# A change to a kernel

A Trainium2 kernel in raw Bass. Each change is traced through the code before it is run; then its result is given, and at the end why.

## The inputs

From the reference program:

~~~python
kernel_name = 'mk_vit_tower_d2_tok_img768_r4_0a89f5'
~~~

The reference program's inputs, by name, type and shape:

~~~text
x: float32 [8, 64, 112, 112]
L0_tok_W: float32 [192, 576]
L0_tok_b: float32 [192]
L0_attn_W_qkv: float32 [192, 576]
L0_attn_W_proj: float32 [192, 192]
L0_attn_b_proj: float32 [192]
L0_attn_temp: float32 [8, 1, 1]
L0_ffn_fc1_w: float32 [768, 192]
L0_ffn_fc1_b: float32 [768]
L0_ffn_fc2_w: float32 [192, 768]
L0_ffn_fc2_b: float32 [192]
L0_ffn_gate_pair: float32 [6, 2, 192]
L0_ffn_atom_in_w: float32 [5, 768, 192]
L0_ffn_atom_in_b: float32 [5, 768]
L0_ffn_atom_out_w: float32 [5, 192, 768]
L0_ffn_atom_out_b: float32 [5, 192]
L0_ffn_balance_bias: float32 [6, 2]
L1_attn_Wq: float32 [192, 192]
L1_attn_Wk: float32 [192, 192]
L1_attn_Wv: float32 [192, 192]
L1_attn_Wu: float32 [192, 192]
L1_attn_Wg: float32 [36, 192]
L1_attn_Wo: float32 [192, 192]
L1_attn_prior_mu: float32 [1, 1, 12, 16]
L1_attn_prior_log_tau: float32 [1, 1, 12, 1]
L1_ffn_ln_w: float32 [192]
L1_ffn_w_router: float32 [192, 16]
L1_ffn_wi: float32 [16, 192, 768]
L1_ffn_wo: float32 [16, 768, 192]
~~~

## The kernel

This version passes the check below. Parts that the changes do not touch are left out, as marked.

~~~python
from contextlib import ExitStack
import numpy as np
import concourse.bass as bass
from concourse import mybir
ALU = mybir.AluOpType
ACT = mybir.ActivationFunctionType
AX = mybir.AxisListType
F32 = mybir.dt.float32
U32 = mybir.dt.uint32
B, CIN, IMG = 8, 64, 112
D = 192
DH = D // 2
OUTW = IMG // 2
T = 2 * OUTW
L = OUTW * OUTW
NC = L // T
NQ = NC // 4
# ... lines 18 to 26 left out
E, CAP = 16, 64
EP = 32
RN, SD, MEAN, PROB = D, D + 1, D + 2, D + 3
ROW = D + 4
TPASS = 4
FAR = float(1 << 20)
NEG = -1.0e30
STAGE_COLUMNS = 10624
# ... lines 35 to 40 stand in the diff
    "mixing": "gram gk prodk prodq t1sb mix att0 norm0",
    "hidden": "hid",
# ... lines 43 to 70 left out
        self.sem, self.names, self.at = sem, names.split(), 0
    def mark(self, instruction, name):
        assert self.names[self.at % len(self.names)] == name, (name, self.names, self.at)
        instruction.then_inc(self.sem, 1)
        self.at += 1
    def value(self, done, name):
        return done * len(self.names) + self.names.index(name) + 1
def build_tower(nc, xin, packed, out, rows, wi, wo_e, nb=B):
    where, total = pack_columns()
    ctx = ExitStack()
    with ctx:
# ... lines 82 to 86 left out
        PS = ctx.enter_context(nc.psum_tensor("PS", [128, 8, 512], F32))
# ... lines 88 to 90 left out
        def bank(k, p, n):
            return PS[0:p, k, 0:n]
# ... lines 93 to 98 left out
        halves = {n: w(n).rearrange("p (k n) -> p k n", k=2)
                  for n in ("wq0", "wk0", "wvT", "wproj", "fc1", "wqkv", "wug", "wo", "router", "atom_in")}
        fc2 = w("fc2").rearrange("p (k n) -> p k n", k=FT)
        ident, tri, ones, zeros = w("ident"), w("tri"), w("ones"), w("zeros")
        cos = w("cos").rearrange("p (c d) -> p c d", d=HD // 2)
        sin = w("sin").rearrange("p (c d) -> p c d", d=HD // 2)
        eps_ln, eps_rms = w("eps")[:, 0:1], w("eps")[:, 1:2]
        U = sb("U", [128, STAGE_COLUMNS])
# ... lines 107 to 119 left out
        hx = h[:, :, 0:D]
        hold_c = sb("hc", [128, NC * D])
        hc = hold_c[0:T, :].rearrange("p (c n) -> p c n", c=NC)
        xs = sb("xs", [128, 2, PLANES, SLAB * OUTW])
        xg = sb("xg", [T, 4, D])
        xh = sb("xh", [T, 4, D])
        xT = sb("xT", [DH, 2, 4, T])
# ... lines 127 to 130 left out
        mv = [sb(f"mv{n}", [T, NC, 2]) for n in range(4)]
        rs = [sb(f"rs{n}", [T, NC]) for n in range(4)]
# ... lines 133 to 188 left out
        qT = stage("qT", [128, 3, 3, T])
        kT = stage("kT", [128, 3, T])
# ... lines 191 to 196 stand in the diff
        prio = stage("prio", [T, E, NC])
        rtmp = stage("rtmp", [T, E, NC])
# ... lines 199 to 201 left out
        rn = sb("rn", [T, NC])
# ... lines 203 to 225 left out
        S = {n: sem(n) for n in (
            "held packed_in atoms_in piece_in x_in0 x_in1 leads_given slots_kept "
            "conv_done conv_out xg_ready gram_read xh_ready turned xt_ready mix_done bias_in att_rsum h1_ready "
            "fc1_done gelu_done patches_done h2_ready ug_done ug_out gates_kept before_kept us_done uprod_done s_kept "
            "qk_done v_done rope_done qk_ready v_out squared rn_ready c_ready v3_ready kt_done qt_done kt_out qt_out "
            "s_done s_out st_done st_out o_done o_out osum_ready osq_out ovar osd_out oln_ready "
# ... lines 232 to 255 left out
        dT = Steps(sem("vector_stats4"), "stat agg keep")
# ... lines 257 to 259 left out
        dI = Steps(sem("vector_rms"), "mean sq ms rn keep")
        dQ = Steps(sem("vector_rstd4"), "one_sd rstd")
        aQ = Steps(sem("scalar_sd4"), "sd")
        aI = Steps(sem("scalar_rms"), "rms")
# ... lines 264 to 272 left out
        def ch(t, i, c, n=1):
            return t[:, bass.ds(4 * i + c, n)]
        def one(ap):
            return ap.rearrange("p a n -> p (a n)")
# ... lines 277 to 281 left out
        def hold(eng):
            eng.sem_inc(S["held"], 1)
# ... lines 284 to 359 left out
        def _(pe):
# ... lines 361 to 423 left out
            def chain_mirror(b):
                pe.wait_ge(dB.sem, dB.value(b, "g1"))
                pB.mark(tr(bank(2, DH, DH), gram[:, 0, DH:D], ident[0:DH, 0:DH]), "mirror")
            def chain_products(b):
                pe.wait_ge(dB.sem, dB.value(b, "g2"))
                for bk, name in ((4, "wk0"), (5, "wq0")):
                    for n in range(2):
                        for k in range(2):
                            m = mm(PS[0:DH, bk, n * D:(n + 1) * D], gram[:, k, n * DH:(n + 1) * DH],
                                   halves[name][:, k, :], start=k == 0, stop=k == 1)
                pB.mark(m, "gw")
            def chain_logits(b):
                pe.wait_ge(dB.sem, dB.value(b, "pq"))
                for n in range(2):
                    for k in range(2):
                        mm(PS[0:DH, 2, n * DH:(n + 1) * DH], halves["wq0"][:, k, n * DH:(n + 1) * DH],
                           gk[:, k, n * DH:(n + 1) * DH], start=k == 0, stop=k == 1)
                for k in range(2):
                    mm(bank(3, DH, D), ones[0:DH, 0:DH], prodk[:, k, :], start=k == 0, stop=k == 1)
                for n in range(2):
                    for k in range(2):
                        m = mm(PS[0:DH, 3, D + n:D + n + 1], prodq[:, k, n * DH:(n + 1) * DH], ones[0:DH, 0:1],
                               start=k == 0, stop=k == 1)
                pB.mark(m, "qk")
# ... lines 448 to 453 left out
            def chain_mixing(b):
                pe.wait_ge(dB.sem, dB.value(b, "t1"))
                for n in range(2):
                    for k in range(2):
# ... lines 458 to 463 stand in the diff
                    chain_products(b)
                    chain_logits(b)
# ... lines 466 to 469 left out
                def stage_c(i, more):
                    q = b * (TPASS * NQ) + i
                    g = b * NQ + i
                    for p in range(2):
                        pe.wait_ge(S["xt_ready"], 2 * q + p + 3)
                        pe.wait_ge(S["h1_ready"], 2 * g + p + 1)
                        tile_pair(p, 6 + p, xT, mix, D).then_inc(S["mix_done"], 1)
                        if more:
                            turn(q + 1, p)
                def route_sums():
                    pe.wait_ge(dR.sem, dR.value(after, "onehot"))
                    flat = onehot[:, :, :].rearrange("p e c -> p (e c)")
                    mm(bank(2, T, E * NC), tri, flat, start=True, stop=True)
# ... lines 483 to 494 stand in the diff
                    hold(pe)
                    for k in range(2):
                        m = tr(PS[0:DH, 5, k * NCLS:(k + 1) * NCLS], xc[:, k * DH:(k + 1) * DH],
# ... lines 498 to 615 left out
            def back(b, more):
# ... lines 617 to 648 left out
                def turn_part(c, n, bk):
                    for k in range(3):
                        t = tr(PS[:, bk, k * T:(k + 1) * T],
                               qk[:, c, n * HL + 4 * k:n * HL + 4 * k + 4, :].rearrange("p h d -> p (h d)"),
# ... lines 653 to 673 stand in the diff
                    if c == 0:
                        pe.wait_ge(S["v_out"], 2 * g + 1)
# ... lines 676 to 680 left out
                def turn_queries(i, c, routed=False):
                    g = b * NQ + i
                    if c and routed:
                        pe.wait_ge(S["rt_xt"], 2 * (g - 2) + c - 1)
# ... lines 685 to 688 left out
                def turn_outputs(i, p, last=False):
                    g = b * NQ + i
                    pe.wait_ge(S["oln_ready"], 2 * g + p + 1)
                    if p:
                        pe.wait_ge(S["ot_out"], 2 * g + 1)
                    else:
                        pe.wait_ge(*((S["o_out"], 4 * g + 5) if last else (S["qt_out"], 4 * g + 5)))
                    for j in range(2):
                        for k in range(2):
                            m = tr(PS[0:DH, 1, (2 * k + j) * T:(2 * k + j + 1) * T],
                                   osum[:, 2 * p + j, k * DH:(k + 1) * DH], ident[0:T, 0:T])
                    m.then_inc(S["ot_done"], 1)
                def project_outputs(i, p, last=False):
                    g = b * NQ + i
                    pe.wait_ge(S["ot_out"], 2 * g + p + 1)
                    if not last and p == 0:
                        pe.wait_ge(S["v_out"], 2 * g + 4)
                    tile_pair(p, p, oT, halves["wo"], D).then_inc(S["wo_done"], 1)
# ... lines 707 to 721 left out
                def new_state(i, c):
                    g = b * NQ + i
                    pe.wait_ge(S["v3_ready"], 4 * g + c + 5)
                    pe.wait_ge(S["st_out"], 4 * g + c + 1)
                    for k in range(3):
                        for j in range(4):
                            m = mm(PS[32 * j:32 * j + 32, 7, k * 3 * HD:(k + 1) * 3 * HD],
                                   qk[:, c, HL + 4 * k + j, :],
                                   v3[:, c, 4 * k + j, :, :].rearrange("p j d -> p (j d)"),
                                   start=False, stop=False, skip_group_check=True)
                    m.then_inc(S["st_done"], 1)
# ... lines 733 to 752 left out
                def outputs(i, c):
                    g = b * NQ + i
                    for j in range(4):
                        pe.wait_ge(S["s_out"], 16 * g + 4 * c + j + 1)
                        for k in range(3):
                            n = 4 * k + j
                            for at in range(0, T, 32):
                                to = min(at + 32, T)
# ... lines 761 to 769 left out
                def stage_h(i, first=False, last=False, routed=False):
# ... lines 771 to 787 left out
                    for c in range(1, 4):
# ... lines 789 to 794 left out
                        else:
                            if not last:
                                pe.wait_ge(S["qt_out"], 4 * (b * NQ + i) + 4)
                                if routed:
                                    pe.wait_ge(S["lg_out"], b * NQ + i)
                                turn_pair(i + 1, 0)
# ... lines 801 to 807 stand in the diff
                    outputs(i, 3)
                for p in range(2):
                    turn_pair(0, p)
                stage_h(0, first=True)
                stage_h(1)
# ... lines 813 to 840 stand in the diff
            with pe.Fori(0, nb - 1) as b:
# ... lines 842 to 847 stand in the diff
            pR.mark(mm(bank(3, T, E * NC), ones[0:T, 0:T], flat, start=True, stop=True), "sums")
            with pe.Fori(0, NQ) as i:
                fill(nb - 1, i)
# ... lines 851 to 889 left out
        def _(act):
            A = nc.scalar.activation
# ... lines 892 to 898 left out
            def pair_out(q, p, bk):
                act.wait_ge(S["turned"], 2 * q + p + 3)
                A(xT[:, :, 2 * p:2 * p + 2, :], bank(bk, DH, 4 * T).rearrange("p (k c t) -> p k c t", k=2, c=2),
                  ACT.Copy).then_inc(S["xt_ready"], 1)
# ... lines 903 to 905 left out
            def residual(b, i):
                for p in range(2):
                    act.wait_ge(S["res_ready"], 2 * (b * NQ + i) + p + 1)
                    for c in (2 * p, 2 * p + 1):
                        row = one(ch(h, i, c))
                        m = A(hs[:, c, :], row[:, 0:D], ACT.Identity, scale=row[:, SD:SD + 1],
                              bias=row[:, MEAN:MEAN + 1])
                    m.then_inc(S["xs_ready"], 1)
            def conv_deviation(b, i):
# ... lines 915 to 920 stand in the diff
            def chain_exp(b):
# ... lines 922 to 925 left out
            def route_exp(b):
                act.wait_ge(dR.sem, dR.value(b, "shift"))
                aR.mark(A(rtmp[:, :, :], rtmp[:, :, :], ACT.Exp), "exp")
            def front(b, after=None):
# ... lines 930 to 932 left out
                def first_normal(i, p):
# ... lines 934 to 936 left out
                    for c in (2 * p, 2 * p + 1):
                        m = A(xh[:, c, :], one(ch(hc, i, c)), ACT.Identity, scale=ch(rs[0], i, c),
                              bias=ch(nbias0, i, c))
# ... lines 940 to 947 stand in the diff
                def mixed(i):
# ... lines 949 to 959 stand in the diff
                act.wait_ge(dC.sem, dC.value(b * NQ, "keep"))
                deviations(1, aR2, slice(0, 4), "sd0")
                xt_out(b * (TPASS * NQ) + NQ)
                act.wait_ge(dC.sem, dC.value(b * NQ + NQ - 1, "keep"))
                deviations(1, aR2, slice(4, NC), "sd")
                def gelus(i):
                    g = b * NQ + i
                    act.wait_ge(S["patches_done"], 2 * g + 2)
                    for f in range(FT):
                        act.wait_ge(S["fc1_done"], FT * g + f + 1)
                        A(hid[:, f, :, :].rearrange("p c t -> p (c t)"), PS[:, 2 + f % 4, 0:4 * T], ACT.Gelu,
                          bias=w("fc1_b")[:, f:f + 1]).then_inc(S["gelu_done"], 1)
# ... lines 972 to 1002 left out
                act.wait_ge(dD.sem, dD.value(b * NQ + NQ - 1, "keep"))
                deviations(2, aR3, slice(4, NC), "sd")
                def ug_to_sbuf(i, more):
# ... lines 1006 to 1009 left out
                    for p in range(2):
                        act.wait_ge(S["ug_done"], 2 * g + p + 1)
                        A(ug[:, 2 * p:2 * p + 2, :], bank(2 + p, T, 2 * GU).rearrange("p (c n) -> p c n", c=2),
                          ACT.Copy).then_inc(S["ug_out"], 1)
# ... lines 1014 to 1020 left out
                aG.mark(A(gates[:, :, :], gates[:, :, :], ACT.Sigmoid), "gates")
                aG.mark(A(state[:, 0, :, :, :], spread(zeros[:, 0:9 * HD].rearrange("p (k d) -> p k d", k=3), 2, 4),
                          ACT.Copy),
# ... lines 1024 to 1046 stand in the diff
                        act.wait_ge(S["rt_turned"], 2 * (b * NQ + behind) + 2)
                        act.wait_ge(S["x_kept"], b * NQ + behind + 2)
                        hold(act)
                    for p in range(2):
                        act.wait_ge(S["turned"], 2 * q + p + 1)
                        hold(act)
                        for c in (2 * p, 2 * p + 1):
                            m = A(xh[:, c, :], one(ch(hx, i, c)), ACT.Identity, scale=ch(rs[2], i, c),
                                  bias=ch(nbias, i, c))
                        m.then_inc(S["xh_ready"], 1)
                def v_out(i, p):
                    g = b * NQ + i
                    act.wait_ge(S["v3_ready"], 4 * g + 4)
                    act.wait_ge(S["v_done"], 2 * g + p + 1)
                    A(vs[:, 2 * p:2 * p + 2, :], bank((6, 0)[p], T, 2 * D).rearrange("p (c n) -> p c n", c=2),
                      ACT.Copy).then_inc(S["v_out"], 1)
                def square(i, c):
                    g = b * NQ + i
                    act.wait_ge(S["qk_ready"], 4 * g + c + 5)
                    A(rope1[:, c, :, :], qk[:, c, :, 0:HD], ACT.Square).then_inc(S["squared"], 1)
                def roots(i, p):
                    act.wait_ge(dH.sem, dH.value(b * NQ + i, f"ss{p}"))
                    A(nrm[:, 2 * p:2 * p + 2, :], nrm[:, 2 * p:2 * p + 2, :], ACT.Sqrt).then_inc(S["rn_ready"], 1)
# ... lines 1070 to 1077 left out
                def state_out(i, c):
                    act.wait_ge(S["st_done"], 4 * (b * NQ + i) + c + 5)
                    for j in range(4):
                        lanes = slice(32 * j, 32 * j + 32)
                        m = A(state[lanes, (c + 1) % 2, :, j, :],
                              PS[lanes, 7, 0:9 * HD].rearrange("p (k d) -> p k d", k=3), ACT.Copy)
                    m.then_inc(S["st_out"], 1)
# ... lines 1085 to 1091 left out
                def outputs_turned(i, p, bk):
                    act.wait_ge(S["ot_done"], 2 * (b * NQ + i) + p + 1)
                    A(oT[:, :, 2 * p:2 * p + 2, :], bank(bk, DH, 4 * T).rearrange("p (k c t) -> p k c t", k=2, c=2),
                      ACT.Copy).then_inc(S["ot_out"], 1)
                def stage_h(i, first=False, last=False, routed=False):
# ... lines 1097 to 1134 left out
                    state_out(i, 2)
                    if routed:
# ... lines 1137 to 1147 stand in the diff
                normal(0)
                for p in range(2):
                    pair_out(b * (TPASS * NQ) + 3 * NQ, p, 6)
                stage_h(0, first=True)
                stage_h(1)
# ... lines 1153 to 1177 stand in the diff
            with act.Fori(0, nb - 1) as b:
# ... lines 1179 to 1184 stand in the diff
            def rows_turned(e):
                act.wait_ge(S["moe_turned"], e + 1)
# ... lines 1187 to 1190 left out
            def hidden(e):
                act.wait_ge(S["moe_o"], 2 * e + 3)
                for f in (0, 2, 4):
                    act.wait_ge(S["moe_f"], 6 * e + f + 7)
                    A(mh[:, f, :], PS[:, 2 + f % 4, :], ACT.Relu).then_inc(S["moe_ra"], 1)
# ... lines 1196 to 1201 left out
        def _(dve):
            tt, ts, stt = nc.vector.tensor_tensor, nc.vector.tensor_scalar, nc.vector.scalar_tensor_tensor
            red, cp = nc.vector.tensor_reduce, nc.vector.tensor_copy
            def settle(steps, done, name):
                dve.wait_ge(steps.sem, steps.value(done, name))
# ... lines 1207 to 1293 left out
            def conv_normal(b, i):
                g = b * NQ + i
                dve.wait_ge(aA.sem, aA.value(g, "sd"))
# ... lines 1297 to 1314 left out
                    conv_normal(0, i)
            def chain_gram(b):
# ... lines 1317 to 1325 stand in the diff
                dB.mark(tt(prodk[:, :, :], gw[0], halves["wk0"], ALU.mult), "pk")
                dB.mark(tt(prodq[:, :, :], gw[1], halves["wq0"], ALU.mult), "pq")
            def chain_logits(b):
# ... lines 1329 to 1340 left out
            def chain_softmax(b):
# ... lines 1342 to 1344 left out
                nc.vector.reciprocal(rsum[:, :], rsum[:, :]).then_inc(S["att_rsum"], 1)
                dve.wait_ge(S["att_rsum"], b + 1)
                dB.mark(tt(att0[:, :, :], att0[:, :, :], spread(rsum[:, :], 2, DH), ALU.mult), "att")
            def chain_projected(b):
                dve.wait_ge(pB.sem, pB.value(b, "t1"))
                dB.mark(cp(t1sb[:, :, :], bank(2, DH, 2 * D).rearrange("p (k n) -> p k n", k=2)), "t1")
# ... lines 1351 to 1356 stand in the diff
                dR.mark(tt(lg[:, :, :], lg[:, :, :], spread(rn[:, :], 1, E), ALU.mult), "scale")
                settle(dR, b, "scale")
# ... lines 1359 to 1369 left out
            def route_prob(b):
                dve.wait_ge(aR.sem, aR.value(b, "exp"))
                dR.mark(red(prob[:, :], rtmp[:, :, :].rearrange("p e c -> p c e"), AX.X, ALU.add), "psum")
                settle(dR, b, "psum")
                dR.mark(nc.vector.reciprocal(prob[:, :], prob[:, :]), "prob")
                settle(dR, b, "prob")
                dR.mark(tt(prs[:, :], prob[:, :], rn[:, :], ALU.mult), "prs")
                dR.mark(cp(h[:, :, PROB], prob[:, :]), "keepp")
            def route_order(b):
                dve.wait_ge(pR.sem, pR.value(b, "sums"))
                flat = [t[:, :, :].rearrange("p e c -> p (e c)") for t in (prio, rtmp, onehot)]
                dR.mark(nc.vector.tensor_tensor_scan(flat[0], w("reset")[:, 0:E * NC], bank(3, T, E * NC), 0.0,
                                                     ALU.mult, ALU.add), "scan")
                settle(dR, b, "scan")
                dR.mark(tt(flat[0], flat[0], bank(3, T, E * NC), ALU.subtract), "excl")
                settle(dR, b, "excl")
                dR.mark(tt(flat[0], flat[0], bank(2, T, E * NC), ALU.add), "prio")
            def route_places(b):
# ... lines 1388 to 1397 left out
                dR.mark(ts(posx[:, :], posx[:, :], w("poff")[:, bass.ds(b, 1)], None, ALU.add), "posx")
                settle(dR, b, "posx")
# ... lines 1400 to 1412 stand in the diff
                        dve.wait_ge(S["bias_in"], 2 * NQ * b + i + 1)
                        dve.wait_ge(S["mix_done"], 2 * g + p + 3)
                        add_pair(i, p, 6 + p, x=hc, to=hc).then_inc(S["h1_ready"], 1)
                    prepare_next()
                    dve.wait_ge(S["h1_ready"], 2 * g + 4)
                    stats(dC, g, i, 1, x=hc)
# ... lines 1419 to 1421 left out
                def first_normal():
                    dve.wait_ge(S["h1_ready"], 2 * NQ * b + 2 * NQ + 2)
                    dve.wait_ge(aR2.sem, aR2.value(b, "sd0"))
                    dR2.mark(nc.vector.reciprocal(rs[1][:, 0:4], rs[1][:, 0:4]), "rstd0")
                    settle(dR2, b, "rstd0")
                    dE.mark(cp(cres[:, :], h_class), "h")
# ... lines 1428 to 1442 stand in the diff
                def patches(b, after):
                    def next_quad(i):
                        normalise(b * (TPASS * NQ) + NQ + i + 1, i + 1, 1, x=hc)
                    def fed(i, amid=lambda: None, more_picks=True):
# ... lines 1447 to 1450 left out
                        for p in range(2):
                            dve.wait_ge(S["bias_in"], 2 * NQ * b + NQ + i + 1)
                            dve.wait_ge(S["patches_done"], 2 * g + p + 3)
                            add_pair(i, p, 6 + p, x=hc).then_inc(S["h2_ready"], 1)
# ... lines 1455 to 1461 left out
                    if after is not None:
                        route_places(after)
                        dve.wait_ge(S["x_kept"], NQ * after + NQ + 1)
# ... lines 1465 to 1546 left out
                    dve.wait_ge(aR3.sem, aR3.value(b, "sd"))
# ... lines 1548 to 1571 left out
            def back(b, more):
# ... lines 1573 to 1668 left out
                def deviation(i, p):
                    pair = slice(2 * p, 2 * p + 2)
                    dve.wait_ge(S["osd_out"], 2 * (b * NQ + i) + p + 1)
                    dL.mark(nc.vector.reciprocal(ost[:, pair, :], ost[:, pair, :]), f"rec{p}")
                def projected(i, p):
                    g = b * NQ + i
# ... lines 1675 to 1697 stand in the diff
                    stats(dT, g, i, 3)
                def stage_h(i, first=False, last=False, behind=False):
                    if behind:
                        dve.wait_ge(S["turned"], 2 * (b * (TPASS * NQ) + 3 * NQ + i) + 4)
# ... lines 1702 to 1728 left out
                    weigh(i, 1, last)
                    masked(i, 3)
# ... lines 1731 to 1785 stand in the diff
            route_places(nb - 1)
            dve.wait_ge(S["x_kept"], NQ * nb + 1)
            with dve.Fori(0, NQ) as i:
                picks(nb - 1, i)
                unrouted(nb - 1, i)
                dve.wait_ge(S["slots_done"], 4 * (NQ * (nb - 1) + i) + 8)
                slots_sum(nb - 1)
            dve.wait_ge(S["slots_kept"], NQ * nb + 1)
# ... lines 1794 to 1799 left out
            cp(sidx[:, :, :], empty[:, :, :].rearrange("p b e -> p e b")).then_inc(S["index_ready"], 1)
# ... lines 1801 to 1807 left out
            def expert(e, k2, s, first=False, more=True):
                dve.wait_ge(S["moe_o"], 2 * e + 3)
                for f in (1, 3, 5):
                    dve.wait_ge(S["moe_f"], 6 * e + f + 7)
                    ts(mh[:, f, :], PS[:, 2 + f % 4, :], 0.0, None, ALU.max).then_inc(S["moe_rd"], 1)
# ... lines 1813 to 1836 left out
        def _(pool):
            tt, ts, cp = nc.gpsimd.tensor_tensor, nc.gpsimd.tensor_scalar, nc.gpsimd.tensor_copy
            pool.wait_ge(S["packed_in"], 16)
            give_leads(pool, gates_kept=1, v3_ready=4, qk_ready=4, slots_done=4)
            def add_bias(b, i, ready, name, x):
                pool.wait_ge(S["xh_ready"], ready)
                tt(ch(x, i, 0, 4), ch(x, i, 0, 4), spread(w(name), 1, 4), ALU.add).then_inc(S["bias_in"], 1)
            def scaled(b, i):
                for p in range(2):
                    pool.wait_ge(S["res_ready"], 2 * (b * NQ + i) + p + 1)
# ... lines 1847 to 1857 stand in the diff
                    add_bias(b, i, 2 * (b * (TPASS * NQ) + NQ + i) + 2, "fc2_b", hc)
                pool.wait_ge(dR3.sem, dR3.value(b, "agg"))
                hold(pool)
# ... lines 1861 to 1863 left out
                cp(usum[0:1, 0, :], taumu[0:1]).then_inc(S["before_kept"], 1)
                with pool.Fori(0, NQ) as i:
# ... lines 1866 to 1873 left out
                    cp(ch(gates, i, 0, 4), ug[:, :, D:GU]).then_inc(S["gates_kept"], 1)
                def rotated(i, c):
                    g = b * NQ + i
                    pool.wait_ge(S["rope_done"], 4 * g + c + 1)
                    pool.wait_ge(S["st_done"], 4 * g + c + 1)
# ... lines 1879 to 1944 left out
            image(0)
# ... lines 1946 to 1951 stand in the diff
            pool.wait_ge(S["rows_written"], 16 * NQ * nb + 16)
            pool.wait_ge(S["out_written"], 16 * NQ * nb + 16)
            def gather(e, s, n, first=False):
                if not first:
                    pool.wait_ge(S["moe_y"], 2 * e)
                cp(gi[s][:, :], gidx[:, bass.ds(e, 1), :].rearrange("p a b -> p (a b)")).then_inc(S["gi_ready"], 1)
# ... lines 1958 to 1963 left out
            def scatter(e, k2, s, first=False):
                if not first:
                    pool.wait_ge(S[f"scattered{s}"], 64 * k2)
                cp(si[s][:, :], sidx[:, bass.ds(e, 1), :].rearrange("p a b -> p (a b)")).then_inc(S["si_ready"], 1)
# ... lines 1968 to 2038 left out
        "router": _ktiles(np.pad(a["L1_ffn_w_router"], ((0, 0), (0, EP - E))), DH),
# ... lines 2040 to 2077 left out
~~~

## The check

Each version is built for the chip and then run in the instruction-level simulator with its race detector on. The run must end, and the outputs must be finite and agree with the reference within bounds. A version can fail by a data race, a semaphore race, a deadlock, NaN or inf, wrong values, a read of memory that it has not written, or a refusal by the build. The simulator fills memory that was never written with NaN and refuses most reads of bytes that still belong to an earlier tile.

## Change 1, to the kernel above

~~~diff
--- before.py
+++ after.py
@@ -35,6 +35,7 @@
 STARTS = {"class": 2692, "sums": 2692, "route": 2692, "kept": 5228, "logits": 10176}
 PIECE = 15
 PIECE_AT = 7728
+XR_AT = 6528
 GRAM_AT = 144
 GROUPS = {
     "attend": "att o3 vs osum v3 qT kT",
@@ -191,6 +192,7 @@
         state = sb("state", [128, 2, 3, 4, 3 * HD])
         ost = sb("ost", [T, 4, HL])
         oT = xT
+        xR = U[0:DH, XR_AT:XR_AT + 2 * 4 * T].rearrange("p (k c t) -> p k c t", k=2, c=4)
         osq = U[0:T, o3_at + 3 * HL * 3 * HD:o3_at + 3 * HL * 3 * HD + 2 * D].rearrange("p (c n) -> p c n", c=2)
         lg = stage("lg", [T, E, NC])
         onehot = stage("onehot", [T, E, NC])
@@ -458,6 +460,25 @@
                         m = mm(PS[0:DH, 3, n * D:(n + 1) * D], halves["wvT"][:, k, n * DH:(n + 1) * DH],
                                t1sb[:, k, :], start=k == 0, stop=k == 1)
                 pB.mark(m, "mix")
+            def router_turn(b, n, p, bk, x):
+                pe.wait_ge(S["rt_xh"], 2 * (b * NQ + n) + p + 1)
+                for j in range(2):
+                    for k in range(2):
+                        t = tr(PS[0:DH, bk, (2 * k + j) * T:(2 * k + j + 1) * T],
+                               x[:, 2 * p + j, k * DH:(k + 1) * DH], ident[0:T, 0:T])
+                t.then_inc(S["rt_turned"], 1)
+            def router_logits(b, n, bk, x):
+                pe.wait_ge(S["rt_xt"], 2 * (b * NQ + n) + 2)
+                for c in range(4):
+                    for k in range(2):
+                        m = mm(PS[0:T, bk, 4 * T + c * E:4 * T + (c + 1) * E], x[:, k, c, :], halves["router"][:, k, 0:E],
+                               start=k == 0, stop=k == 1)
+                m.then_inc(S["lg_done"], 1)
+            def last_turned(b):
+                for p in range(2):
+                    router_turn(b, NQ - 1, p, 4 + p, xg)
+            def last_logits(b):
+                router_logits(b, NQ - 1, 4, xR)
             def front(b, after=None):
                 if after is None:
                     chain_mirror(b)
@@ -483,12 +504,14 @@
                     pR.mark(mm(bank(3, T, E * NC), ones[0:T, 0:T], flat, start=True, stop=True), "sums")
                 for p in range(2):
                     turn(b * (TPASS * NQ), p)
-                stage_c(0, True)
-                if after is not None:
-                    route_sums()
-                with pe.Fori(1, NQ - 1) as i:
-                    stage_c(i, True)
-                stage_c(NQ - 1, False)
+                for i in range(NQ):
+                    stage_c(i, i < NQ - 1)
+                    if after is not None and i == 1:
+                        last_turned(after)
+                    if after is not None and i == 2:
+                        last_logits(after)
+                    if after is not None and i == 4:
+                        route_sums()
                 def class_turned():
                     pe.wait_ge(dE.sem, dE.value(b, "xc"))
                     pe.wait_ge(S["gelu_done"], FT * NQ * b + 4)
@@ -653,21 +676,9 @@
                                ident[0:T, 0:T])
                     return t
                 def turn_routed(n, p):
-                    g = b * NQ + n
-                    pe.wait_ge(S["rt_xh"], 2 * g + p + 1)
-                    for j in range(2):
-                        for k in range(2):
-                            t = tr(PS[0:DH, 6, (2 * k + j) * T:(2 * k + j + 1) * T],
-                                   xh[:, 2 * p + j, k * DH:(k + 1) * DH], ident[0:T, 0:T])
-                    t.then_inc(S["rt_turned"], 1)
-                def logits(n):
-                    g = b * NQ + n
-                    pe.wait_ge(S["rt_xt"], 2 * g + 2)
-                    for c in range(4):
-                        for k in range(2):
-                            m = mm(PS[0:T, 6, 4 * T + c * E:4 * T + (c + 1) * E], xT[:, k, c, :], halves["router"][:, k, 0:E],
-                                   start=k == 0, stop=k == 1)
-                    m.then_inc(S["lg_done"], 1)
+                    router_turn(b, n, p, 6, xh)
+                def logits(n, x=xT):
+                    router_logits(b, n, 6, x)
                 def turn_keys(i, c):
                     g = b * NQ + i
                     pe.wait_ge(S["qk_ready"], 4 * g + c + 5)
@@ -801,7 +812,11 @@
                             if more:
                                 gram_behind(i)
                         outputs(i, c - 1)
-                        new_state(i, c)
+                        if last and c == 3:
+                            pe.wait_ge(S["v3_ready"], 4 * (b * NQ + i) + 8)
+                            pe.sem_inc(S["st_done"], 1)
+                        else:
+                            new_state(i, c)
                     if not last:
                         turn_pair(i + 1, 1)
                     carried(i, 3, last)
@@ -813,28 +828,23 @@
                 with pe.Fori(2, NQ - 1) as i:
                     stage_h(i, routed=True)
                 stage_h(NQ - 1, last=True, routed=True)
+                if more:
+                    chain_mirror(b + 1)
                 pe.wait_ge(S["lg_out"], b * NQ + NQ - 1)
                 turn_routed(NQ - 2, 0)
+                if more:
+                    chain_products(b + 1)
                 pe.wait_ge(S["rt_xt"], 2 * (b * NQ + NQ - 2) + 1)
                 turn_routed(NQ - 2, 1)
-                logits(NQ - 2)
                 turn_outputs(NQ - 1, 0, last=True)
-                if more:
-                    chain_mirror(b + 1)
-                    chain_products(b + 1)
-                turn_outputs(NQ - 1, 1, last=True)
-                project_outputs(NQ - 1, 0, last=True)
+                logits(NQ - 2, xR)
                 if more:
                     chain_logits(b + 1)
+                project_outputs(NQ - 1, 0, last=True)
+                turn_outputs(NQ - 1, 1, last=True)
                 project_outputs(NQ - 1, 1, last=True)
-                pe.wait_ge(S["lg_out"], b * NQ + NQ)
-                turn_routed(NQ - 1, 0)
-                pe.wait_ge(S["rt_xt"], 2 * (b * NQ + NQ - 1) + 1)
-                turn_routed(NQ - 1, 1)
                 if more:
                     chain_projected(b + 1)
-                logits(NQ - 1)
-                if more:
                     chain_mixing(b + 1)
             conv_stage()
             front(0)
@@ -842,6 +852,8 @@
                 back(b, more=True)
                 front(b + 1, after=b)
             back(nb - 1, more=False)
+            last_turned(nb - 1)
+            last_logits(nb - 1)
             pe.wait_ge(dR.sem, dR.value(nb - 1, "onehot"))
             flat = onehot[:, :, :].rearrange("p e c -> p (e c)")
             mm(bank(2, T, E * NC), tri, flat, start=True, stop=True)
@@ -915,6 +927,32 @@
                 act.wait_ge(dA.sem, dA.value(b * NQ + i, "keep"))
                 hold(act)
                 aA.mark(A(ch(rs[0], i, 0, 4), ch(mv[0], i, 0, 4)[:, :, 1], ACT.Sqrt, bias=eps_ln[0:T]), "sd")
+            def router_deviation(b, n):
+                act.wait_ge(dT.sem, dT.value(b * NQ + n, "keep"))
+                hold(act)
+                aQ.mark(A(ch(rs[3], n, 0, 4), ch(mv[3], n, 0, 4)[:, :, 1], ACT.Sqrt, bias=eps_ln[0:T]), "sd")
+            def router_rows(b, n, x):
+                act.wait_ge(S["rt_xh"], 2 * (b * NQ + n) + 2)
+                hold(act)
+                A(ch(hx, n, 0, 4), x[:, :, :], ACT.Copy).then_inc(S["x_kept"], 1)
+            def router_turned(b, n, p, bk, to):
+                act.wait_ge(S["rt_turned"], 2 * (b * NQ + n) + p + 1)
+                A(to[:, :, 2 * p:2 * p + 2, :], bank(bk, DH, 4 * T).rearrange("p (k c t) -> p k c t", k=2, c=2),
+                  ACT.Copy).then_inc(S["rt_xt"], 1)
+            def router_kept(b, n, bk):
+                act.wait_ge(S["lg_done"], b * NQ + n + 1)
+                hold(act)
+                A(lg[:, :, bass.ds(4 * n, 4)].rearrange("p e c -> p c e"),
+                  PS[0:T, bk, 4 * T:4 * T + 4 * E].rearrange("p (c e) -> p c e", c=4), ACT.Copy)\
+                    .then_inc(S["lg_out"], 1)
+            def last_turned(b):
+                for p in range(2):
+                    router_turned(b, NQ - 1, p, 4 + p, xR)
+                router_rows(b, NQ - 1, xg)
+            def last_kept(b):
+                router_kept(b, NQ - 1, 4)
+                act.wait_ge(dI.sem, dI.value(b, "ms"))
+                aI.mark(A(rn[:, :], rn[:, :], ACT.Sqrt, bias=eps_rms[0:T]), "rms")
             def chain_norm(b):
                 act.wait_ge(pB.sem, pB.value(b, "qk"))
                 aB.mark(A(norm0[:, :], bank(3, DH, D + 2), ACT.Sqrt), "norm")
@@ -940,8 +978,8 @@
                     m.then_inc(S["xh_ready"], 1)
                 act.wait_ge(dA.sem, dA.value(b * NQ + NQ - 1, "nbias"))
                 if after is not None:
-                    act.wait_ge(S["rt_turned"], 2 * NQ * b)
-                    act.wait_ge(S["x_kept"], NQ * b + 1)
+                    act.wait_ge(S["rt_turned"], 2 * NQ * b - 2)
+                    act.wait_ge(S["x_kept"], NQ * b)
                     hold(act)
                 for p in range(2):
                     first_normal(0, p)
@@ -949,11 +987,16 @@
                     for p in range(2):
                         pair_out(b * (TPASS * NQ) + i, p, p)
                         first_normal(i + 1, p)
-                mixed(0)
-                if after is not None:
-                    route_exp(after)
-                with act.Fori(1, NQ - 1) as i:
+                for i in range(NQ - 1):
                     mixed(i)
+                    if after is not None and i == 0:
+                        router_deviation(after, NQ - 1)
+                    if after is not None and i == 1:
+                        last_turned(after)
+                    if after is not None and i == 2:
+                        last_kept(after)
+                    if after is not None and i == 3:
+                        route_exp(after)
                 xt_out(b * (TPASS * NQ) + NQ - 1)
                 def deviations(n, steps, chunks, name):
                     steps.mark(A(rs[n][:, chunks], mv[n][:, chunks, 1], ACT.Sqrt, bias=eps_ln[0:T]), name)
@@ -1024,23 +1067,13 @@
                         "state0")
             def back(b, more):
                 def deviation_routed(n):
-                    act.wait_ge(dT.sem, dT.value(b * NQ + n, "keep"))
-                    hold(act)
-                    aQ.mark(A(ch(rs[3], n, 0, 4), ch(mv[3], n, 0, 4)[:, :, 1], ACT.Sqrt, bias=eps_ln[0:T]), "sd")
+                    router_deviation(b, n)
                 def x_out(n):
-                    act.wait_ge(S["rt_xh"], 2 * (b * NQ + n) + 2)
-                    hold(act)
-                    A(ch(hx, n, 0, 4), xh[:, :, :], ACT.Copy).then_inc(S["x_kept"], 1)
-                def routed_turned(n, p):
-                    act.wait_ge(S["rt_turned"], 2 * (b * NQ + n) + p + 1)
-                    A(xT[:, :, 2 * p:2 * p + 2, :], bank(6, DH, 4 * T).rearrange("p (k c t) -> p k c t", k=2, c=2),
-                      ACT.Copy).then_inc(S["rt_xt"], 1)
+                    router_rows(b, n, xh)
+                def routed_turned(n, p, to=xT):
+                    router_turned(b, n, p, 6, to)
                 def logits_kept(n):
-                    act.wait_ge(S["lg_done"], b * NQ + n + 1)
-                    hold(act)
-                    A(lg[:, :, bass.ds(4 * n, 4)].rearrange("p e c -> p c e"),
-                      PS[0:T, 6, 4 * T:4 * T + 4 * E].rearrange("p (c e) -> p c e", c=4), ACT.Copy)\
-                        .then_inc(S["lg_out"], 1)
+                    router_kept(b, n, 6)
                 def normal(i, behind=None):
                     q = b * (TPASS * NQ) + 3 * NQ + i
                     if behind is not None:
@@ -1137,11 +1170,16 @@
                         logits_kept(i - 2)
                     if not last:
                         pair_out(b * (TPASS * NQ) + 3 * NQ + i + 1, 0, 6)
+                    if last:
+                        deviation_routed(i - 1)
                     square_outputs(i, 0)
                     deviation(i, 0)
-                    if not first:
+                    if not first and not last:
                         deviation_routed(i - 1)
-                    state_out(i, 3)
+                    if last:
+                        act.sem_inc(S["st_out"], 1)
+                    else:
+                        state_out(i, 3)
                     if not last:
                         pair_out(b * (TPASS * NQ) + 3 * NQ + i + 1, 1, 6)
                 act.wait_ge(dR3.sem, dR3.value(b, "nbias"))
@@ -1153,25 +1191,18 @@
                 with act.Fori(2, NQ - 1) as i:
                     stage_h(i, routed=True)
                 stage_h(NQ - 1, last=True, routed=True)
+                routed_turned(NQ - 2, 0, xR)
+                x_out(NQ - 2)
                 square_outputs(NQ - 1, 1)
-                routed_turned(NQ - 2, 0)
+                routed_turned(NQ - 2, 1, xR)
                 deviation(NQ - 1, 1)
-                routed_turned(NQ - 2, 1)
-                x_out(NQ - 2)
+                outputs_turned(NQ - 1, 0, 1)
                 logits_kept(NQ - 2)
-                outputs_turned(NQ - 1, 0, 1)
+                if more:
+                    chain_norm(b + 1)
                 outputs_turned(NQ - 1, 1, 1)
                 if more:
-                    chain_norm(b + 1)
-                deviation_routed(NQ - 1)
-                if more:
                     chain_exp(b + 1)
-                x_out(NQ - 1)
-                for p in range(2):
-                    routed_turned(NQ - 1, p)
-                logits_kept(NQ - 1)
-                act.wait_ge(dI.sem, dI.value(b, "ms"))
-                aI.mark(A(rn[:, :], rn[:, :], ACT.Sqrt, bias=eps_rms[0:T]), "rms")
             with act.Fori(0, NQ) as i:
                 conv_deviation(0, i)
             front(0)
@@ -1179,6 +1210,9 @@
                 back(b, more=True)
                 front(b + 1, after=b)
             back(nb - 1, more=False)
+            router_deviation(nb - 1, NQ - 1)
+            last_turned(nb - 1)
+            last_kept(nb - 1)
             route_exp(nb - 1)
             with act.Fori(0, NQ) as i:
                 residual(nb - 1, i)
@@ -1317,9 +1351,10 @@
                 dve.wait_ge(S["gram_read"], NQ * b + NQ + 1)
                 dB.mark(cp(gram[:, 0, :], PS[0:DH, 7, GRAM_AT:GRAM_AT + D]), "g0")
                 dB.mark(cp(gram[:, 1, DH:D], PS[0:DH, 7, GRAM_AT + D:GRAM_AT + D + DH]), "g1")
-            def chain_products(b):
+            def chain_mirrored(b):
                 dve.wait_ge(pB.sem, pB.value(b, "mirror"))
                 dB.mark(cp(gram[:, 1, 0:DH], bank(2, DH, DH)), "g2")
+            def chain_products(b):
                 dve.wait_ge(pB.sem, pB.value(b, "gw"))
                 gw = [bank(k, DH, 2 * D).rearrange("p (k n) -> p k n", k=2) for k in (4, 5)]
                 dB.mark(cp(gk[:, :, :], gw[0]), "gk")
@@ -1351,6 +1386,33 @@
             def chain_mixing(b):
                 dve.wait_ge(pB.sem, pB.value(b, "mix"))
                 dB.mark(cp(mix[:, :, :], bank(3, DH, 2 * D).rearrange("p (k n) -> p k n", k=2)), "mix")
+            def router_scale(b, n):
+                dve.wait_ge(aQ.sem, aQ.value(b * NQ + n, "sd"))
+                hold(dve)
+                dQ.mark(ts(ch(h, n, 0, 4)[:, :, SD], ch(rs[3], n, 0, 4), 1.0, None, ALU.add), "one_sd")
+                dQ.mark(nc.vector.reciprocal(ch(rs[3], n, 0, 4), ch(rs[3], n, 0, 4)), "rstd")
+            def router_pair(b, n, p, x):
+                if p == 0:
+                    settle(dQ, b * NQ + n, "rstd")
+                hold(dve)
+                for c in (2 * p, 2 * p + 1):
+                    m = ts(x[:, c, :], one(ch(hx, n, c)), one(ch(mv[3], n, c)[:, :, 0:1]), ch(rs[3], n, c),
+                           ALU.subtract, ALU.mult)
+                m.then_inc(S["rt_xh"], 1)
+            def last_routed(b):
+                router_scale(b, NQ - 1)
+                for p in range(2):
+                    router_pair(b, NQ - 1, p, xg)
+            def last_square(b):
+                dI.mark(cp(h[:, :, MEAN], mv[3][:, :, 0]), "mean")
+                dI.mark(tt(rn[:, :], rs[3][:, :], rs[3][:, :], ALU.mult), "sq")
+                settle(dI, b, "sq")
+                dI.mark(tt(rn[:, :], rn[:, :], mv[3][:, :, 1], ALU.mult), "ms")
+            def last_rms(b):
+                dve.wait_ge(aI.sem, aI.value(b, "rms"))
+                dI.mark(nc.vector.reciprocal(rn[:, :], rn[:, :]), "rn")
+                settle(dI, b, "rn")
+                dI.mark(cp(h[:, :, RN], rn[:, :]), "keep")
             def route_choice(b):
                 dve.wait_ge(S["lg_out"], NQ * b + NQ + 1)
                 by_chunk = lg[:, :, :].rearrange("p e c -> p c e")
@@ -1400,13 +1462,12 @@
             def front(b, after=None):
                 if after is None:
                     chain_gram(b)
+                    chain_mirrored(b)
                     chain_products(b)
                     chain_logits(b)
                     chain_softmax(b)
                     chain_projected(b)
                     chain_mixing(b)
-                else:
-                    route_choice(after)
                 def mixed(i, prepare_next):
                     g = b * NQ + i
                     for p in range(2):
@@ -1428,15 +1489,19 @@
                     dE.mark(ts(xc[:, :], h_class, mv[1][0:NCLS, 0, 0:1], rs[1][0:NCLS, 0:1], ALU.subtract, ALU.mult),
                             "xc")
                     next_quad(-1)
-                mixed(0, lambda: None)
-                if after is not None:
-                    route_prob(after)
-                mixed(1, lambda: None)
-                if after is not None:
-                    route_order(after)
-                with dve.Fori(2, NQ - 1) as i:
-                    mixed(i, lambda: None)
-                mixed(NQ - 1, first_normal)
+                for i in range(NQ):
+                    mixed(i, first_normal if i == NQ - 1 else lambda: None)
+                    if after is not None and i == 0:
+                        last_routed(after)
+                    if after is not None and i == 1:
+                        last_square(after)
+                    if after is not None and i == 2:
+                        last_rms(after)
+                        route_choice(after)
+                    if after is not None and i == 3:
+                        route_prob(after)
+                    if after is not None and i == 4:
+                        route_order(after)
                 dve.wait_ge(aR2.sem, aR2.value(b, "sd"))
                 dR2.mark(nc.vector.reciprocal(rs[1][:, 4:NC], rs[1][:, 4:NC]), "rstd")
                 settle(dR2, b, "rstd")
@@ -1675,23 +1740,9 @@
                     dve.wait_ge(S["wo_done"], 2 * g + p + 1)
                     add_pair(i, p, p).then_inc(S["h3_ready"], 1)
                 def routed_scale(n):
-                    g = b * NQ + n
-                    dve.wait_ge(aQ.sem, aQ.value(g, "sd"))
-                    hold(dve)
-                    dQ.mark(ts(ch(h, n, 0, 4)[:, :, SD], ch(rs[3], n, 0, 4), 1.0, None, ALU.add), "one_sd")
-                    dQ.mark(nc.vector.reciprocal(ch(rs[3], n, 0, 4), ch(rs[3], n, 0, 4)), "rstd")
+                    router_scale(b, n)
                 def routed_pair(n, p):
-                    if p == 0:
-                        settle(dQ, b * NQ + n, "rstd")
-                    hold(dve)
-                    for c in (2 * p, 2 * p + 1):
-                        m = ts(xh[:, c, :], one(ch(hx, n, c)), one(ch(mv[3], n, c)[:, :, 0:1]), ch(rs[3], n, c),
-                               ALU.subtract, ALU.mult)
-                    m.then_inc(S["rt_xh"], 1)
-                def routed(n):
-                    routed_scale(n)
-                    for p in range(2):
-                        routed_pair(n, p)
+                    router_pair(b, n, p, xh)
                 def h3_stats(i):
                     g = b * NQ + i
                     dve.wait_ge(S["h3_ready"], 2 * g + 4)
@@ -1731,55 +1782,50 @@
                     if not first:
                         h3_stats(i - 1)
                     weigh(i, 2, last)
+                    if last and more:
+                        dve.wait_ge(S["st_out"], 4 * (b * NQ + NQ))
+                        hold(dve)
+                        chain_gram(b + 1)
                     variance(i, 0)
+                    if last:
+                        dve.wait_ge(S["rt_turned"], 2 * (b * NQ + NQ - 3) + 2)
+                        dve.wait_ge(S["x_kept"], b * NQ + NQ - 1)
+                        hold(dve)
+                        routed_scale(NQ - 2)
                     deviation(i, 0)
+                    if last:
+                        routed_pair(NQ - 2, 0)
                     weigh(i, 3, last)
                 stage_h(0, first=True)
                 stage_h(1)
                 with dve.Fori(2, NQ - 1) as i:
                     stage_h(i, behind=True)
                 stage_h(NQ - 1, last=True, behind=True)
-                def hidden_behind():
-                    dve.wait_ge(S["rt_turned"], 2 * (b * NQ + NQ - 3) + 2)
-                    dve.wait_ge(S["x_kept"], b * NQ + NQ - 1)
-                    hold(dve)
-                    routed(NQ - 2)
-                hidden_behind()
                 if more:
-                    dve.wait_ge(S["st_out"], 4 * (b * NQ + NQ) + 1)
-                    hold(dve)
-                    chain_gram(b + 1)
+                    chain_mirrored(b + 1)
+                routed_pair(NQ - 2, 1)
                 variance(NQ - 1, 1)
+                if more:
+                    chain_products(b + 1)
                 deviation(NQ - 1, 1)
                 if more:
-                    chain_products(b + 1)
+                    chain_logits(b + 1)
                 projected(NQ - 1, 0)
                 projected(NQ - 1, 1)
-                h3_stats(NQ - 1)
-                if more:
-                    chain_logits(b + 1)
-                dve.wait_ge(S["rt_turned"], 2 * (b * NQ + NQ - 2) + 2)
-                dve.wait_ge(S["x_kept"], b * NQ + NQ)
-                hold(dve)
-                routed(NQ - 1)
-                dI.mark(cp(h[:, :, MEAN], mv[3][:, :, 0]), "mean")
-                dI.mark(tt(rn[:, :], rs[3][:, :], rs[3][:, :], ALU.mult), "sq")
-                settle(dI, b, "sq")
-                dI.mark(tt(rn[:, :], rn[:, :], mv[3][:, :, 1], ALU.mult), "ms")
                 if more:
                     chain_softmax(b + 1)
                     chain_projected(b + 1)
                     chain_mixing(b + 1)
-                dve.wait_ge(aI.sem, aI.value(b, "rms"))
-                dI.mark(nc.vector.reciprocal(rn[:, :], rn[:, :]), "rn")
-                settle(dI, b, "rn")
-                dI.mark(cp(h[:, :, RN], rn[:, :]), "keep")
+                h3_stats(NQ - 1)
             conv_stage()
             front(0)
             with dve.Fori(0, nb - 1) as b:
                 back(b, more=True)
                 front(b + 1, after=b)
             back(nb - 1, more=False)
+            last_routed(nb - 1)
+            last_square(nb - 1)
+            last_rms(nb - 1)
             route_choice(nb - 1)
             route_prob(nb - 1)
             route_order(nb - 1)
@@ -1847,11 +1893,13 @@
                     tt(xo[:, 2 * p:2 * p + 2, :], ch(hx, i, 2 * p, 2), spread(w("lnw")[0:T], 1, 2), ALU.mult)\
                         .then_inc(S["xo_ready"], 1)
             def image(b, after=None):
+                with pool.Fori(0, NQ) as i:
+                    add_bias(b, i, 2 * (b * (TPASS * NQ) + i) + 2, "bproj", hc)
                 if after is not None:
                     pool.wait_ge(S["x_kept"], NQ * after + NQ + 1)
                     hold(pool)
-                with pool.Fori(0, NQ) as i:
-                    add_bias(b, i, 2 * (b * (TPASS * NQ) + i) + 2, "bproj", hc)
+                    pool.wait_ge(S["lg_out"], NQ * after + NQ + 1)
+                    hold(pool)
                 with pool.Fori(0, NQ) as i:
                     if after is not None:
                         scaled(after, i)
@@ -1946,6 +1994,9 @@
             with pool.Fori(1, nb) as b:
                 image(b, after=b - 1)
             pool.wait_ge(S["x_kept"], NQ * nb + 1)
+            hold(pool)
+            pool.wait_ge(S["lg_out"], NQ * nb + 1)
+            hold(pool)
             with pool.Fori(0, NQ) as i:
                 scaled(nb - 1, i)
             pool.wait_ge(S["index_ready"], 1)
~~~

### Trace

1. Hunks in order.
   - Adds `XR_AT` and `xR` (U columns 6528 to 7424, 96 partitions).
   - PE: router helpers take a bank and a source. The last quad's routing moves into `front` (banks 4, 5, source `xg`), and `stage_c` is unrolled. The last quad skips `new_state(i, 3)` for a `sem_inc`. The tail of `back` is reordered, and an epilogue is added.
   - ACT: the same helpers, front waits lowered by one quad, `state_out(i, 3)` replaced by a `sem_inc`, tail reordered.
   - DVE: `chain_products` is split, `chain_gram` is moved into the last `stage_h`, and the rms and router work moves to `front`.
   - Pool: `add_bias` goes ahead of the `x_kept` wait, and `lg_out` waits are added.

2. Constants: L = 3136, T = 112, NC = 28, NQ = 7. `x_kept` carries a lead of 1 (all quads kept is NQ*b+NQ+1), as does `lg_out`; `rt_turned` has none. The front's new `x_kept >= NQ*b` and `rt_turned >= 2*NQ*b - 2` therefore mean quads 0 to 5 of the earlier image. Quad 6 now uses `xg`, so `xh` is free to overwrite.

3. Is `xg` free when `last_routed` writes it? Its gram reads end at `gram_read`, which DVE awaits in `chain_gram` before that front. Later overwriting follows `dve.wait_ge(S["x_kept"], NQ * after + NQ + 1)`, which covers `router_rows`, and `route_choice`'s `lg_out` wait, which follows the PE turns. Both readers are covered.

4. What does `xR` lie over? The attend names are "att o3 vs osum v3 qT kT". Printed shapes or uses suggest o3 2304, vs 768, osum 768, v3 2304, qT 1008, kT 336. With two att buffers of 12*112 the sum is 10176, exactly the "logits" start. On that layout v3 starts at 6528, and `xR` covers v3 chunks 0 and 1 (576 each). The last quad's `new_state` 0 and 1 are earlier on PE than `turn_routed(NQ-2, 0)`, whose `rt_turned` ACT awaits. MATMULs complete in program order by the Trainium skill's TensorE page, so those reads are over. The declaration lines are left out, so this layout is an inference.

5. Does early `chain_gram` hit att? The mixing sizes (six of 384, 192, 194) total 2690, fitting the next start of 2692, so `gram` is at 0 to 384, in att buffer 0. Chunk 3 would use buffer 1, from 1344. `chain_gram` comes after `weigh(i, 2, last)`, which consumes chunk 2's output, so buffer 0 is idle. `prodq` reaches 1536, but it is written in `chain_products`, after `weigh(i, 3, last)`. The split at "g2" matches this.

6. Bank 7: DVE reads gram there after `st_out >= 4*(b*NQ+NQ)`, one below the old value. `new_state` waits 4g+c+1, so the lead is 1 and this value means `state_out(i, 2)` is done. No state work later in that image touches bank 7, because chunk 3's matmul and copy are gone. The shorter wait is sufficient.

7. Can ACT's `sem_inc` satisfy a wait meant for `state_out(i, 2)`? ACT is strict FIFO by the Trainium skill's PSUM page. `square_outputs(i, 0)` follows `state_out(i, 2)`; DVE's `variance(i, 0)` uses its result, and ACT's `deviation(i, 0)` needs that variance before the `sem_inc`. The increment is ordered behind the copy even without `more`.

8. Can PE's `sem_inc(S["st_done"])` overtake `new_state(i, 2)`? The old `st_out` 4g+4 wait is removed; `v3_ready` 4g+8 stays. Iteration c = 3 must score chunk 3, which needs turned keys copied out. If those turns are issued after `new_state(i, 2)`, their completion implies its completion. The lines with that order are left out. No printed line shows a failure.

9. Banks 2, 4, 5 in the tail: `chain_mirror` waits "g1", after `masked(i, 3)` and `weigh(i, 2)`, and after PE's own score waits in `outputs(i, 3)`. `chain_products` waits "g2", issued after `weigh(i, 3)`. Whether chunk 3's output uses bank 2 is in left-out lines; `turn_outputs(..., last=True)` tying bank 1 to `o_out` points away from it.

10. The `rt_xh` wait in the removed turns of quad 6 also ensured banks 0 and 1 were read before `turn` in the next front. Now `chain_projected` waits "att", and DVE runs `projected(NQ-1, 0)` and `(…, 1)` before `chain_softmax`. The reads precede. Bank 6: `stage_c(0)` waits `xt_ready`, which ACT gives after `logits_kept(NQ-2)`.

11. Deadlock in the tail, with b = 0: g1 lets mirror run, then `turn_routed(5, 0)` needs `rt_xh`, from `routed_pair(5, 0)` inside the last stage. ACT's `x_out(5)` needs `routed_pair(5, 1)`, after `chain_mirrored`, which needs only mirror. PE's products need g2; DVE's variance 1 needs the square after `x_out`. PE's `chain_logits` needs pq; ACT's norm needs qk; DVE's logits precede `projected`, whose inputs come from PE without the softmax. `chain_exp` follows, then softmax, projection, mixing. No cycle appears.

12. Deadlock in front: DVE routes after `mixed(0)`, needing ACT's deviation after ACT `mixed(0)`. PE turns after `stage_c(1)`, which needs `h1_ready` only from DVE `mixed(0)`. Logits follow `stage_c(2)`, needing `mixed(1)`; ACT keeps them and takes "ms", issued after `mixed(1)`. DVE's choice follows `mixed(2)`, exp follows ACT `mixed(3)`, sums follow `stage_c(4)`, needing `mixed(3)`; `route_order` follows `mixed(4)`. Pool's biases no longer sit behind `x_kept`, which would have closed a cycle with the new late `router_rows`.

13. Front banks 4 and 5: mixing uses 6 and 7, turning 0 and 1, sums 2 and 3. `router_logits` writes bank 4 only after both `rt_xt` increments, so ACT's reads are finished. fc1 starts after `route_sums`, behind `lg_out`. After the final `back`, `last_turned` waits `rt_xh`, which follows every DVE step.

14. Same-engine hazards: `router_pair` settles "rstd" before reading `rs[3]`, which also serves "sq" in `last_square`; "ms" settles "sq"; `last_rms` settles "rn". Each Steps name is still marked once per turn in sequence.

15. Pool: `scaled` now waits `x_kept` and `lg_out`, so nothing it stages can overwrite `xR` before the logits are taken. The DMA code that loads pieces from column 7728 is left out; `xR` ends at 7424.

16. Weighing: no printed line leads to a fault. The riskiest new access is `gram` written while chunk 3's attention is still running, closed by its position after `weigh(i, 2, last)`. The residual risk is step 8's increment and unseen bank use, either of which would show as a race. The forecast is a pass.

Verdict before the run: it passes the check (chance of passing: 75 in 100).

### Result

The version failed with a semaphore race.

~~~text
SemaphoreRace: PE (I-6774) increments semaphore 145:st_done from 227 to 228 and is not ordered after Activation (I-9373)'s wait for it >= 227, which can be met by PE (I-6688) (incremented it to 227) and also by this update: on hardware the wait may pass after either.
~~~

## Trying a fix

The PE increment from 227 to 228 is the bare `pe.sem_inc(S["st_done"], 1)`; at g = 55, 4g + 8 = 228. Activation's wait for 227 is `state_out(i, 2)`: 4g + 2 + 5. The increment to 227 comes from `new_state(i, 2)`, on its last matmul. Replacing `new_state(i, 3)` dropped its wait for `st_out` at 4g + 4 = 224, and `v3_ready` orders the bare increment after neither that matmul nor Activation's wait. Step 8 saw the wait go but dismissed it. Earlier images likely get the order from the left-out `gram_behind`, called under `more`. The repair restores the PE wait, met once chunk 2's state is copied. Activation's bare `st_out` increment, 224 to 225, has the mirrored slip, so it gets back `state_out(i, 3)`'s wait for `st_done` at 4g + 8.

~~~diff
--- before.py
+++ after.py
@@ -815,4 +815,5 @@
                         if last and c == 3:
                             pe.wait_ge(S["v3_ready"], 4 * (b * NQ + i) + 8)
+                            pe.wait_ge(S["st_out"], 4 * (b * NQ + i) + 4)
                             pe.sem_inc(S["st_done"], 1)
                         else:
@@ -1178,4 +1179,5 @@
                         deviation_routed(i - 1)
                     if last:
+                        act.wait_ge(S["st_done"], 4 * (b * NQ + i) + 8)
                         act.sem_inc(S["st_out"], 1)
                     else:
~~~

Activation's wait for 227 now precedes its copy, whose increment to 224 releases PE's 228, which releases Activation's 225. Both bare increments are ordered, and their totals stay unchanged. The two waits stand where the version before the change had them, so a cycle is unlikely. The remaining risk is a second fault in the final image's new epilogue or in bank use on left-out lines, which the first message may have hidden. Chance of passing: 80 in 100.

The patched version passed the check.

The run confirms that the added order removes the race; it was not run on a chip. The PE wait cures the fault. No run tested the Activation wait alone, and "has the mirrored slip" is not borne out: by step 7 the `st_out` increment already follows the copy counted to 224. That wait adds more order than needed, and ties Activation to PE's increment again. The `gram_behind` remark guesses at left-out lines.

## Why change 1 failed

For a wait for at least a count, another increment is safe if it is ordered after the wait, or after the increments that the wait counted. This comes from the check's rule for semaphores. Before the change, the increment rode on chunk 3's last matmul, behind `new_state`'s own `st_out` wait and behind the earlier matmuls, which complete in program order.

The Trainium skill's PSUM page says that a sequencer increment waits only for the dispatch of earlier engine work. An early one could thus release ACT onto an unfinished bank 7. Whether another PE wait already implies that those matmuls are complete is not settled by the printed lines, so harm on a chip is unclear (not run).

The trace in hindsight. Step 8 reached the right line and asked one of the two questions that matter: is the increment ordered behind `new_state(i, 2)`'s completion? A yes would have been enough, but the step rested it on an "if" about score turns in left-out lines. It never asked whether the increment comes after ACT's wait for 4g+7. The message shows that the check found neither order.

Its close, "No printed line shows a failure", was too strong: the removed wait, the bare increment and `state_out`'s wait value are all printed, and together they called for a proof. Step 16's "no printed line leads to a fault" repeats this. It did list the increment as residual risk, yet ranked the `gram` write above it.

Comparing the two waits of `new_state` with the one kept in its replacement would have shown which order was lost.

Step 7 asked the same question of `act.sem_inc(S["st_out"], 1)` and answered it with a chain through `variance(i, 0)`. That chain puts the increment behind the copy that a wait for 4g+4 counts, and it serves the PE wait of the patched version as well as DVE's.

To carry over. When a producing instruction is replaced by a bare `sem_inc`, list every wait and every completion order that went with it. Then show, for each wait for at least a count on that semaphore that does not count the increment but that it could help to meet, that the increment is ordered after that wait or after the increments that the wait counts.
